# A change to a kernel

A Trainium2 kernel in raw Bass. Each change is traced through the code before it is run; then its result is given, and at the end why.

## The inputs

From the reference program:

~~~python
kernel_name = 'mk_seq_preln_d1_jaxref_r8_657a26'
~~~

The reference program's inputs, by name, type and shape:

~~~text
L0_attn_x: float32 [1, 2048, 128]
L0_attn_wq: float32 [128, 128]
L0_attn_bq: float32 [128]
L0_attn_wk: float32 [128, 128]
L0_attn_bk: float32 [128]
L0_attn_wv: float32 [128, 128]
L0_attn_bv: float32 [128]
L0_attn_wo: float32 [128, 128]
L0_attn_bo: float32 [128]
L0_attn_wqi: float32 [64, 128]
L0_attn_bqi: float32 [64]
L0_attn_wki: float32 [64, 128]
L0_attn_bki: float32 [64]
L0_ffn_ln1_w: float32 [128]
L0_ffn_ln1_b: float32 [128]
L0_ffn_w_qkv: float32 [128, 384]
L0_ffn_w_proj: float32 [128, 128]
L0_ffn_ln2_w: float32 [128]
L0_ffn_ln2_b: float32 [128]
L0_ffn_gate_w: float32 [128, 8]
L0_ffn_gate_b: float32 [8]
L0_ffn_w1: float32 [8, 128, 512]
L0_ffn_w2: float32 [8, 512, 128]
~~~

## The kernel

This version passes the check below. Parts that the changes do not touch are left out, as marked.

~~~python
from contextlib import ExitStack
import concourse.bass as bass
from concourse import mybir
F32 = mybir.dt.float32
BF16 = mybir.dt.bfloat16
I32 = mybir.dt.int32
ALU = mybir.AluOpType
ACT = mybir.ActivationFunctionType
AX_X = mybir.AxisListType.X
P = 128
S = 2048
D = 128
H = 16
DH = D // H
WORK = 64
ASSOC = S - WORK
TOPK = 64
IDX = 64
E = 8
HID = 4 * D
EPS = 1e-5
SCALE = float(DH) ** -0.5
QG = 512
GROUPS = S // QG
TPG = QG // P
TILES = S // P
PASSES = 2
PAIRS = H // 2
PPP = PAIRS // PASSES
STEPS = TILES * PPP
GSTEPS = PASSES * STEPS
SLOTS = 6
KQ = SLOTS * DH
KROWS = KQ + 3
VW = DH + 1
Q_PART = (0, 0, 0, 1, 1, 2)
K_PART = (0, 1, 2, 0, 1, 0)
SLOT_TILES = TILES + E
LOADS = 4
TPL = SLOT_TILES // LOADS
NONE = TILES // 2
MASK = 2.0 ** 117
TAKEN = -3.0e38
KEPT = 3.0e38
STRIPES = 64
TIE = 2.0 ** -100
SHIFT = (0.0, 48.0)
LIMIT = (72.0, 116.0)
ROUNDS = TOPK // 8
COPIES = -(-ASSOC // QG)
PIECES = COPIES + STRIPES // 8 + ROUNDS + 1
FIRST_PIECE = 22
TAIL_OUTPUTS = (5, 6, 8, 10)
TAIL_TRANSPOSE = 13
TAIL_PROJECT = 16
TAIL_END = 19
def piece_at(s):
    k = s - FIRST_PIECE
    return divmod(k, PIECES) if 0 <= k < TPG * PIECES else None
CHECK_STEP = 114
CAREFUL_STEP = 121
KEYS_AHEAD = 4
POOL_QUERIES = 192
def selects(g, s):
    return g < GROUPS - 1 and FIRST_PIECE <= s < FIRST_PIECE + TPG * PIECES
assert FIRST_PIECE % 2 == 0 and TPG * PIECES % 2 == 0
VECTOR_MASKED = [sum(not selects(n // GSTEPS, n % GSTEPS) for n in range(m)) for m in range(GROUPS * GSTEPS + 1)]
def vector_masked(g, s):
    return VECTOR_MASKED[GSTEPS * g + s]
def third_pair_free(n):
    G, s = divmod(n, GSTEPS)
    if G % GROUPS and s <= TAIL_END:
        return False
    if G < GROUPS - 1 and s >= FIRST_PIECE - 1:
        k = s - FIRST_PIECE
        return (0 <= k < TPG * PIECES and COPIES < k % PIECES < PIECES - 1 or
                TPG * PIECES <= k <= CHECK_STEP - FIRST_PIECE or s > CAREFUL_STEP)
    return True
def place_scores():
    last, banks, before = {0: None, 1: None, 2: None}, [], []
    for n in range(2 * GROUPS * GSTEPS):
        allowed = (0, 1, 2) if third_pair_free(n) else (0, 1)
        b = min(allowed, key=lambda i: -1 if last[i] is None else last[i])
        banks.append(b)
        before.append(last[b])
        last[b] = n
    return banks, before
BANKS, LAST_IN_BANKS = place_scores()
def last_in_third(n):
    return max((m for m in range(max(0, n - 64), n) if BANKS[m] == 2), default=None)
def build(nc, in_, out):
    ctx = ExitStack()
    with ctx:
        def sb(name, shape, dt):
            return ctx.enter_context(nc.sbuf_tensor(name, shape, dt))
        def ps(name, shape, dt):
            return ctx.enter_context(nc.psum_tensor(name, shape, dt))
        def sem(name):
            return ctx.enter_context(nc.semaphore(name))
        x = sb("x", [P, TILES, D], F32)
        xT = sb("xT", [P, S], F32)
        Qs = sb("Qs", [P, 2, S], BF16)
        Ks = sb("Ks", [P, 2, S], BF16)
        KA = sb("KA", [P, PAIRS, S], BF16)
        QA = sb("QA", [P, H, QG], BF16)
        VA = sb("VA", [P, TILES, H, VW], F32)
        Pb = sb("Pb", [P, 4, 2 * QG], F32)
        MT = sb("MT", [P, 2, TILES, QG], BF16)
        Mq = sb("Mq", [P, 2, S], BF16)
        sw = sb("sw", [P, ASSOC], F32)
        tie = sb("tie", [P, S], F32)
        kiT = sb("kiT", [IDX, S], F32)
        qiT = sb("qiT", [IDX, S], F32)
        OT = sb("OT", [P, PASSES, 2, QG], F32)
        msc = sw[0:H, 0:2 * QG].rearrange("p (a n) -> p a n", a=2)
        Ms = sw[0:H, 2 * QG:2 * QG + 3 * QG // 2].bitcast(BF16).rearrange("p (a n) -> p a n", a=3)
        att = sb("att", [P, TPG, D], F32)
        attT = sb("attT", [P, QG], F32)
        mx = sb("mx", [P, TILES, H], F32)
        ngm = sb("ngm", [P, TILES, H], F32)
        nq = sb("nq", [P, TILES, H], F32)
        ok = sb("ok", [P, TILES, H], F32)
        mv = sb("mv", [P, TILES, 2], F32)
        st = sb("st", [P, TILES, 6], F32)
        ve = sb("ve", [P, TILES], F32)
        rs = sb("rs", [P, TILES], F32)
        rt = sb("rt", [P, TILES], F32)
        mhalf = sb("mhalf", [P, TILES], F32)
        top8 = sb("top8", [P, 8], F32)
        last8 = sb("last8", [P, TPG, 2, 8], F32)
        eighth = sb("eighth", [P, 2, TPG], F32)
        cand = sb("cand", [P, STRIPES * 8], F32)
        cm = sb("cm", [P, 4], F32)
        ck = sb("ck", [P, 3, TPG], F32)
        keep = sb("keep", [P, KEYS_AHEAD, QG], BF16)
        rec = sb("rec", [P, 2, H], F32)
        kn = sb("kn", [H, GROUPS], F32)
        kd = sb("kd", [H, 2 + H], F32)
        fl = sb("fl", [P, 4], F32)
        fli = sb("fli", [1, GROUPS + 1], I32)
        ident = sb("ident", [P, P], F32)
        identb = sb("identb", [P, P], BF16)
        ones = sb("ones", [H, P], F32)
        hmask = sb("hmask", [P, H], F32)
        w_q = sb("w_q", [P, 2, D], F32)
        w_k = sb("w_k", [P, 2, D], F32)
        w_v = sb("w_v", [P, 2, D], F32)
        w_o = sb("w_o", [P, 2, D], F32)
        w_i = sb("w_i", [P, 2, IDX], F32)
        colb = sb("colb", [P, 8], F32)
        bv = sb("bv", [P, D], F32)
        bo = sb("bo", [P, D], F32)
        gw = sb("gw", [P, E], F32)
        gb = sb("gb", [P, E], F32)
        rank = sb("rank", [P, E], F32)
        Lo = Mq
        y = tie[:, :].rearrange("p (t d) -> p t d", d=D)
        mtflat = MT[:, :, :, :].rearrange("p a b c -> p (a b c)")
        Kbd = mtflat[:, 0:2 * H * WORK].rearrange("p (a h n) -> p a h n", a=2, h=H)
        sqq = Pb[:, 0, 0:QG]
        sqk = Pb[:, 0, QG:2 * QG]
        qf = Pb[:, 1, 0:QG]
        qr = Pb[:, 1, QG:2 * QG]
        kf = Pb[:, 2, 0:QG]
        kr = Pb[:, 2, QG:2 * QG]
        w1 = mtflat[:, 0:2 * E * HID].bitcast(F32).rearrange("p (e h) -> p e h", e=E)
        w2 = mtflat[:, 2 * E * HID:4 * E * HID].bitcast(F32).rearrange("p (e c d) -> p e c d", e=E, c=4)
        hT = Pb[:, 0, :].rearrange("p (a n) -> p a n", a=2)
        kaflat = KA[:, :, :].rearrange("p a b -> p (a b)").bitcast(F32)
        expert_regions = [0]
        def over_keys(n):
            first = expert_regions[0]
            expert_regions[0] += n
            return kaflat[:, first:first + n]
        xs = over_keys(SLOT_TILES * D).rearrange("p (j d) -> p j d", d=D)
        ys = over_keys(SLOT_TILES * D).rearrange("p (j d) -> p j d", d=D)
        w1s = over_keys(2 * HID).rearrange("p (a h) -> p a h", a=2)
        w2s = over_keys(2 * HID).rearrange("p (a h) -> p a h", a=2)
        gathered = QA[:, :, :].rearrange("p a b -> p (a b)").bitcast(F32)[:, 0:S].rearrange("p (t d) -> p t d", d=D)
        xsT = attT[:, 0:2 * P].rearrange("p (a n) -> p a n", a=2)
        mqflat = Mq[:, :, :].rearrange("p a b -> p (a b)").bitcast(F32)
        routing_regions = [0]
        def over_masks(*shape):
            first, n = routing_regions[0], 1
            for m in shape:
                n *= m
            routing_regions[0] += n
            flat = mqflat[:, first:first + n]
            return flat if len(shape) == 1 else flat.rearrange("p (a b) -> p a b", a=shape[0])
        zeros = over_masks(D)
        before = over_masks(P)
        ones_all = over_masks(P)
        full = over_masks(TILES)
        slot = over_masks(SLOT_TILES)
        earlier = over_masks(E, E)
        lg = over_masks(TILES, E)
        l1 = over_masks(TILES, E)
        lm = over_masks(TILES)
        oh = over_masks(TILES, E)
        sums = over_masks(2, (NONE + TILES) * E).rearrange("p a (t e) -> p a t e", e=E)
        in_expert = over_masks(E)
        begun = over_masks(E, TILES)
        tiles_of = over_masks(E)
        products = over_masks(E, E)
        first_of = over_masks(E)
        end_of = over_masks(E)
        past = over_masks(SLOT_TILES, E)
        expert_f = over_masks(SLOT_TILES)
        expert_i = over_masks(SLOT_TILES).bitcast(I32)
        place_f = over_masks(TILES)
        place_i = over_masks(TILES).bitcast(I32)
        acc = attT[:, :].rearrange("p (t d) -> p t d", d=D)
        qm = attT[:, :].bitcast(BF16)[:, 0:2 * P].rearrange("p (a n) -> p a n", a=2)
        cs = att[:, :, :].rearrange("p t d -> p (t d)")
        Sp = ps("Sp", [P, 4, QG], F32)
        Po = ps("Po", [P, 2, QG], F32)
        X = ps("X", [P, 2, QG], F32)
        def pair(n):
            return X[:, :, :] if BANKS[n] == 2 else Sp[:, 2 * BANKS[n]:2 * BANKS[n] + 2, :]
        qd = [nc.dram_tensor(f"q_rows{a}", [D, SLOTS, S], BF16).ap() for a in range(2)]
        kd_ = [nc.dram_tensor(f"k_rows{a}", [D, SLOTS, S], BF16).ap() for a in range(2)]
        md = [nc.dram_tensor(f"shift_rows{a}", [3, H, S], BF16).ap() for a in range(2)]
        xs_rows = nc.dram_tensor("sorted_tokens", [SLOT_TILES * P, D], F32).ap()
        ys_rows = nc.dram_tensor("sorted_results", [SLOT_TILES * P, D], F32).ap()
        s_x = [sem(f"tokens_loaded{g}") for g in range(GROUPS)]
        s_w = sem("weights_loaded")
        s_moe_w = sem("expert_weights_loaded_and_slots_cleared")
        s_const = sem("constants_ready")
        s_id0 = sem("identity_zeroed")
        s_id = sem("identity_ready")
        s_init = sem("vector_init_done")
        s_ones = sem("operands_filled")
        s_var = sem("variance_ready")
        s_pow = sem("rsqrt_guess_ready")
        s_xg = sem("normalised_tiles_ready")
        s_xt_ps = sem("tiles_transposed")
        s_xT = sem("xT_ready")
        s_q_ps = sem("q_projected")
        s_k_ps = sem("k_projected")
        s_v_ps = sem("v_projected")
        s_i_ps = sem("index_projected")
        s_qf = sem("q_float_ready")
        s_kf = sem("k_float_ready")
        s_qs = sem("q_parts_ready")
        s_ks = sem("k_parts_ready")
        s_va = sem("values_ready")
        s_iT = sem("index_rows_ready")
        s_sqq = sem("q_squares_ready")
# ... lines 249 to 307 left out
        class Careful:
            def __init__(self, n):
                if n < GROUPS:
                    self.selection(n)
                self.q = sem(f"c{n}_head_q_ready")
                self.sc = sem(f"c{n}_scores_ready")
                self.red = sem(f"c{n}_chunk_max_taken")
                self.mx = sem(f"c{n}_head_max_taken")
                self.ngm = sem(f"c{n}_shift_ready")
                self.m_ps = sem(f"c{n}_shift_transposed")
                self.ms = sem(f"c{n}_shift_parts_ready")
                self.md = sem(f"c{n}_shift_rows_stored")
                self.chain = sem(f"c{n}_vector_chain")
            def selection(self, n):
                self.idx_ps = sem(f"c{n}_index_scores_ready")
                self.idx = sem(f"c{n}_index_scores_copied")
                self.mq = sem(f"c{n}_mask_ready")
                self.mt = sem(f"c{n}_mask_transposed")
                self.add = sem(f"c{n}_scores_masked")
# ... lines 327 to 329 left out
        def _(sp):
# ... lines 331 to 347 left out
            def store_parts(a):
                for part, slots, dram, done in ((Ks, K_PART, kd_[a], s_kd), (Qs, Q_PART, qd[a], s_qd)):
                    sp.wait_ge(s_ks if part is Ks else s_qs, GROUPS * (a + 1))
                    for slot in range(SLOTS):
                        src = part[:, slots[slot], :] if slots[slot] < 2 else Lo[:, int(part is Ks), :]
                        sp.dma_start(dram[:, slot, :], src).then_inc(done, 16)
            def load_k(a):
                sp.wait_ge(s_kd, 16 * SLOTS * (a + 1))
                if a:
                    sp.wait_ge(s_qk, GROUPS * GSTEPS)
                else:
                    sp.wait_ge(s_ones, 4)
                rows = kd_[a].rearrange("(j hx d) s n -> hx (d s) j n", hx=2, d=DH)
                for hx in range(2):
                    sp.dma_start(KA[64 * hx:64 * hx + KQ, :, :], rows[hx]).then_inc(s_ka, 16)
            def store_shifts(a):
                for g in range(GROUPS):
                    sp.wait_ge(s_ms, GROUPS * a + g + 1)
                    sp.dma_start(md[a].rearrange("s h n -> h s n")[:, :, g * QG:(g + 1) * QG], Ms
                                 ).then_inc(s_md, 16)
# ... lines 368 to 383 left out
            def transpose_mask(t):
                sp.wait_ge(s_mq, t + 1)
                g, tt = divmod(t, TPG)
                if g >= 2 and tt == 0:
                    sp.wait_ge(s_qk, GSTEPS * (g - 1))
                    sp.wait_ge(s_vm, vector_masked(g - 2, GSTEPS))
                    sp.wait_ge(s_keep, (g - 1) * GSTEPS // PPP)
                sp.dma_start_transpose(MT[:, g % 2, :, tt * P:(tt + 1) * P], Mq[:, t % 2, :]
                                       ).then_inc(s_mt[t % 2], 16)
            def careful(a, groups, c):
                if a == 0:
# ... lines 395 to 397 left out
                    for tt in range(TPG):
                        sp.wait_ge(c.mq, tt + 1)
                        sp.dma_start_transpose(MT[:, g % 2, :, tt * P:(tt + 1) * P], Mq[:, tt % 2, :]
                                               ).then_inc(c.mt, 16)
# ... lines 402 to 532 left out
        def _(act):
            def prologue(a):
                for g in range(GROUPS):
                    G = GROUPS * a + g
# ... lines 537 to 555 left out
            def attention(a):
                for G in range(GROUPS * a, GROUPS * (a + 1)):
                    for s in range(GSTEPS):
                        n = GSTEPS * G + s
                        act.wait_ge(s_qk, n + 1)
                        if n >= 4:
                            act.wait_ge(s_pv, (n - 4) // 2 + 1)
                        nc.scalar.activation(Pb[:, n % 4, :], pair(n), ACT.Exp).then_inc(s_exp, 1)
# ... lines 564 to 572 left out
            def scale_tile(j):
                act.wait_ge(s_xsT_ps, j + 1)
                if j >= 2:
                    act.wait_ge(s_h_ps, j - 1)
                nc.scalar.activation(xsT[:, j % 2, :], X[:, j % 2, 0:P], ACT.Identity, scale=colb[:, 6:7],
                                     bias=colb[:, 7:8]).then_inc(s_xsT, 1)
# ... lines 579 to 587 left out
        def _(pe):
            mm = nc.tensor.matmul
            def transpose_tiles(G):
                pe.wait_ge(s_xg, G + 1)
                if G:
                    pe.wait_ge(s_xT, G)
                for tt in range(TPG):
                    last = nc.tensor.transpose(X[:, 0, tt * P:(tt + 1) * P], att[:, tt, :], ident[:, :])
                last.then_inc(s_xt_ps, 1)
                pe.wait_ge(s_xT, G + 1)
            def prologue(a):
                if a:
                    pe.wait_ge(s_res, GROUPS)
                for g in range(GROUPS):
                    G = GROUPS * a + g
# ... lines 603 to 651 left out
                for g in range(GROUPS):
                    G = GROUPS * a + g
# ... lines 654 to 663 left out
            def third_pair_read(n):
                if last_in_third(n) is not None:
                    pe.wait_ge(s_exp, last_in_third(n) + 1)
            def index_chunk(t, c):
                i = 4 * t + c
                w = min(QG, ASSOC - c * QG)
                if i >= 2:
                    pe.wait_ge(s_idx, i - 1)
                mm(X[:, c % 2, 0:w], qiT[:, t * P:(t + 1) * P], kiT[:, c * QG:c * QG + w], start=True, stop=True
                   ).then_inc(s_idx_ps, 1)
            def check_selection(g):
                pe.wait_ge(s_cok, g + 1)
                nc.tensor.transpose(X[0:1, 1, 0:P], fl[:, 2:3], ident[:, :]).then_inc(s_cok_ps, 1)
            def exact_max(i, t, c):
                with pe.Fori(0, H) as h:
                    pe.wait_ge(c.q, h + (i * H + 1))
                    for ch in range(4):
                        if ch >= 2:
                            pe.wait_ge(c.red, h * 4 + (4 * i * H + ch - 1))
                        for n, (qp, kp) in enumerate(((0, 0), (0, 1), (1, 0))):
                            last = mm(X[:, ch % 2, :], qm[:, qp, :], Ks[:, kp, ch * QG:(ch + 1) * QG],
                                      start=(n == 0), stop=(n == 2), skip_group_check=True)
                        last.then_inc(c.sc, 1)
# ... lines 687 to 711 left out
            def care_for(g):
                pe.wait_ge(s_cflag, g + 1)
                fine = pe.value_load(fli[0:1, g:g + 1], min_val=0, max_val=1)
                with pe.If(fine == 0):
                    careful(0, [g], care[g])
# ... lines 717 to 754 left out
            def tail_outputs(G, tt):
                pe.wait_ge(s_po, 4 * (G + 1))
                if tt >= 2:
                    pe.wait_ge(s_att, TPG * G + tt - 1)
                for i in range(4):
                    last = nc.tensor.transpose(X[:, tt % 2, i * P:(i + 1) * P],
                                               OT[:, i // 2, i % 2, tt * P:(tt + 1) * P], ident[:, :])
                last.then_inc(s_ot_ps, 1)
            def tail_transpose(G):
                pe.wait_ge(s_att, TPG * (G + 1))
                for tt in range(TPG):
                    last = nc.tensor.transpose(X[:, 0, tt * P:(tt + 1) * P], att[:, tt, :], ident[:, :])
                last.then_inc(s_attT_ps, 1)
            def tail_project(G):
                pe.wait_ge(s_attT, G + 1)
                for tt in range(TPG):
                    last = mm(X[:, 1, tt * P:(tt + 1) * P], attT[:, tt * P:(tt + 1) * P], w_o[:, G // GROUPS, :],
                              start=True, stop=True)
                last.then_inc(s_wo_ps, 1)
# ... lines 774 to 778 left out
                def products(s):
                    if s >= 4:
                        weighted_values(G, s - 3)
                    elif g:
                        weighted_values(G - 1, GSTEPS + s - 3)
# ... lines 784 to 814 left out
            def attention(a):
# ... lines 816 to 825 left out
                G = GROUPS * (a + 1) - 1
# ... lines 827 to 868 left out
            def transpose_slots(j):
                if j % TPL == 0:
                    pe.wait_ge(s_x[j // TPL], 32)
                if j >= 2:
                    pe.wait_ge(s_xsT, j - 1)
                nc.tensor.transpose(X[:, j % 2, 0:P], xs[:, j, :], ident[:, :]).then_inc(s_xsT_ps, 1)
            def hidden(j):
                pe.wait_ge(s_xsT, j + 1)
                pe.wait_ge(s_w1s, j + 1)
                if j >= 2:
                    pe.wait_ge(s_h, j - 1)
                for c in range(4):
                    last = mm(Sp[:, j % 2, c * P:(c + 1) * P], w1s[:, j % 2, c * P:(c + 1) * P], xsT[:, j % 2, :],
                              start=True, stop=True)
                last.then_inc(s_h_ps, 1)
            def output(j):
                pe.wait_ge(s_h, j + 1)
                pe.wait_ge(s_w2s, j + 1)
                if j >= 2:
                    pe.wait_ge(s_ys, j - 1)
                for c in range(4):
                    last = mm(Po[:, j % 2, 0:D], hT[:, j % 2, c * P:(c + 1) * P], w2s[:, j % 2, c * D:(c + 1) * D],
                              start=(c == 0), stop=(c == 3), skip_group_check=True)
                last.then_inc(s_y_ps, 1)
# ... lines 893 to 902 left out
        def _(dve):
            v = nc.vector
            def chain(done):
                count = [0]
                def link(ins):
                    count[0] += 1
                    ins.then_inc(done, 1)
                    dve.wait_ge(done, count[0])
                return link
            link = chain(s_chain)
            def statistics(src, n, first=0):
                for t in range(first, TILES):
                    if n == 0 and t % TPG == 0:
                        dve.wait_ge(s_x[t // TPG], 16)
                    last = v.bn_stats(st[:, t, :], src[:, t, :])
                link(last)
                for t in range(TILES):
                    last = v.bn_aggr(mv[:, t, :], st[:, t, :])
                link(last)
                v.tensor_scalar(ve[:, :], mv[:, :, 1], EPS, None, ALU.add).then_inc(s_var, 1)
                dve.wait_ge(s_var, n + 1)
                dve.wait_ge(s_pow, n + 1)
                link(v.tensor_tensor(rt[:, :], rs[:, :], rs[:, :], ALU.mult))
                link(v.tensor_tensor(rt[:, :], rt[:, :], ve[:, :], ALU.mult))
                link(v.tensor_scalar(rt[:, :], rt[:, :], -0.5, 1.5, ALU.mult, ALU.add))
                link(v.tensor_tensor(rs[:, :], rs[:, :], rt[:, :], ALU.mult))
            def normalise(dst, src, t):
                return v.tensor_scalar(dst, src[:, t, :], mv[:, t, 0:1], rs[:, t:t + 1], ALU.subtract, ALU.mult)
            def tiles_for_transpose(src, G):
                if G:
                    dve.wait_ge(s_xt_ps, G)
                for tt in range(TPG):
                    last = normalise(att[:, tt, :], src, (G % GROUPS) * TPG + tt)
                last.then_inc(s_xg, 1)
            def split(full, rest, high, middle, low, link=link):
                link(v.tensor_copy(high, full))
                link(v.tensor_tensor(rest, full, high, ALU.subtract))
                link(v.tensor_copy(middle, rest))
                return v.tensor_tensor(low, rest, middle, ALU.subtract)
            def prologue(a, src):
                if a:
                    dve.wait_ge(s_attT_ps, GROUPS)
                    dve.wait_ge(s_qd, 16 * SLOTS)
                    dve.wait_ge(s_kd, 16 * SLOTS)
                    dve.wait_ge(s_mt[0], 16 * TILES // 2)
                    dve.wait_ge(s_mt[1], 16 * TILES // 2)
                tiles_for_transpose(src, GROUPS * a)
                for g in range(GROUPS):
                    G = GROUPS * a + g
                    cols = slice(g * QG, (g + 1) * QG)
                    if g + 1 < GROUPS:
                        tiles_for_transpose(src, G + 1)
                    dve.wait_ge(s_q_ps, G + 1)
                    if G:
                        dve.wait_ge(s_sqq, G)
                    if a == 0:
                        v.tensor_scalar(qf, Sp[:, 0, :], colb[:, 0:1], SCALE, ALU.add, ALU.mult).then_inc(s_qf, 1)
                    else:
                        v.tensor_scalar(qf, Sp[:, 0, :], SCALE, None, ALU.mult).then_inc(s_qf, 1)
                    dve.wait_ge(s_k_ps, G + 1)
                    if a == 0:
                        v.tensor_scalar(kf, Sp[:, 1, :], colb[:, 1:2], None, ALU.add).then_inc(s_kf, 1)
                    else:
                        v.tensor_copy(kf, Sp[:, 1, :]).then_inc(s_kf, 1)
                    dve.wait_ge(s_qf, G + 1)
                    split(qf, qr, Qs[:, 0, cols], Qs[:, 1, cols], Lo[:, 0, cols]).then_inc(s_qs, 1)
                    dve.wait_ge(s_kf, G + 1)
                    split(kf, kr, Ks[:, 0, cols], Ks[:, 1, cols], Lo[:, 1, cols]).then_inc(s_ks, 1)
                    dve.wait_ge(s_v_ps, G + 1)
                    dve.wait_ge(s_ones, 1)
                    vdst = VA[:, g * TPG:(g + 1) * TPG, :, 0:DH]
                    vsrc = Sp[:, 2, :].rearrange("p (t h d) -> p t h d", t=TPG, h=H)
                    if a == 0:
                        for tt in range(TPG):
                            last = v.tensor_tensor(vdst[:, tt], vsrc[:, tt],
                                                   bv[:, :].rearrange("p (h d) -> p h d", h=H), ALU.add)
                    else:
                        last = v.tensor_copy(vdst, vsrc)
                    last.then_inc(s_va, 1)
                    dve.wait_ge(s_kn_ps, G + 1)
                    v.tensor_reduce(kn[:, g:g + 1], X[0:H, 1, :], AX_X, ALU.max).then_inc(s_kn, 1)
                dve.wait_ge(s_ks, GROUPS * (a + 1))
                for part in range(2):
                    last = v.tensor_tensor(Kbd[:, part], Ks[:, part, ASSOC:S].unsqueeze(1).to_broadcast([P, H, WORK]),
                                           hmask[:, :].unsqueeze(2).to_broadcast([P, H, WORK]), ALU.mult)
                last.then_inc(s_kbd, 1)
                dve.wait_ge(s_kn, GROUPS * (a + 1))
                link(v.tensor_reduce(kd[:, 0:1], kn[:, :], AX_X, ALU.max))
                v.tensor_scalar(kd[:, 2:2 + H], ident[0:H, 0:H], kd[:, 0:1], None, ALU.mult).then_inc(s_kdg, 1)
                for t in range(TILES):
                    n = TILES * a + t
                    dve.wait_ge(s_win_ps, n + 1)
                    v.tensor_reduce(mx[:, t, :],
                                    Sp[:, 2 * (t % 2):2 * (t % 2) + 2, :].rearrange("p b (h n) -> p (b h) n", n=WORK),
                                    AX_X, ALU.max).then_inc(s_win, 1)
                dve.wait_ge(s_win, TILES * (a + 1))
                v.tensor_scalar(ngm[:, :, :], mx[:, :, :], -1.0, -SHIFT[a], ALU.mult, ALU.add).then_inc(s_ngm, 1)
                dve.wait_ge(s_nq_ps, GROUPS * (a + 1))
                link(v.tensor_copy(nq[:, :, :], Po[:, 0, 0:TILES * H].rearrange("p (t h) -> p t h", h=H)))
                dve.wait_ge(s_kb_ps, a + 1)
                link(v.tensor_tensor(nq[:, :, :], nq[:, :, :],
                                     Po[:, 1, 0:H].unsqueeze(1).to_broadcast([P, TILES, H]), ALU.mult))
                if a == 0:
                    link(v.tensor_scalar(ok[:, :, :], nq[:, :, :], 4.0, LIMIT[0] ** 2, ALU.mult, ALU.is_le))
                else:
                    link(v.tensor_scalar(mx[:, :, :], mx[:, :, :], LIMIT[1], None, ALU.add))
                    link(v.tensor_scalar(ok[:, :, :], mx[:, :, :], 0.0, None, ALU.max))
                    link(v.tensor_tensor(mx[:, :, :], ok[:, :, :], mx[:, :, :], ALU.mult))
                    link(v.tensor_tensor(ok[:, :, :], nq[:, :, :], mx[:, :, :], ALU.is_le))
                v.tensor_reduce(fl[:, 0:1], ok[:, :, :].rearrange("p t h -> p (t h)"), AX_X, ALU.min
                                ).then_inc(s_ok, 1)
                for g in range(GROUPS):
                    G = GROUPS * a + g
                    dve.wait_ge(s_m_ps, G + 1)
                    if G:
                        dve.wait_ge(s_md, 16 * G)
                    link(v.tensor_copy(msc[:, 0, :], X[0:H, 1, :]))
                    split(msc[:, 0, :], msc[:, 1, :], Ms[:, 0, :], Ms[:, 1, :], Ms[:, 2, :]).then_inc(s_ms, 1)
                dve.wait_ge(s_ok_ps, a + 1)
                link(v.tensor_reduce(fl[0:1, 1:2], X[0:1, 1, 0:P], AX_X, ALU.min))
                v.tensor_copy(fli[0:1, GROUPS:GROUPS + 1], fl[0:1, 1:2]).then_inc(s_flag, 1)
                dve.wait_ge(s_flag, a + 1)
            def copy_index_scores(k):
                n = min(QG, ASSOC - k * QG)
                return v.scalar_tensor_tensor(out=sw[:, k * QG:k * QG + n], in0=X[:, k % 2, 0:n], scalar=0.0,
                                              in1=tie[:, k * QG:k * QG + n], op0=ALU.max, op1=ALU.add)
            def write_mask(t, threshold):
                return v.tensor_scalar(Mq[:, t % 2, 0:ASSOC], sw[:, :], threshold, -MASK, ALU.is_le, ALU.mult)
            def select(t, k):
                if k < COPIES:
                    i = COPIES * t + k
                    dve.wait_ge(s_idx_ps, i + 1)
                    if k == 0 and t:
                        dve.wait_ge(s_mq, t)
                    copy_index_scores(k).then_inc(s_idx, 1)
                    if k == COPIES - 1:
                        dve.wait_ge(s_idx, i + 1)
                elif k < COPIES + STRIPES // 8:
                    for i in range(8 * (k - COPIES), 8 * (k - COPIES) + 8):
                        last = v.max(cand[:, 8 * i:8 * i + 8], sw[:, i:ASSOC:STRIPES])
                    if k == COPIES + STRIPES // 8 - 1:
                        link(last)
                elif k < PIECES - 2:
                    best = last8[:, t % TPG, 0, :] if k == PIECES - 3 else top8[:, :]
                    link(v.max(best, cand[:, :]))
                    link(v.match_replace(cand[:, :], best, cand[:, :], TAKEN))
                elif k == PIECES - 2:
                    best = last8[:, t % TPG, 1, :]
                    for i, op in enumerate((ALU.max, ALU.min)):
                        v.tensor_reduce(eighth[:, i, t % TPG:t % TPG + 1], cand[:, 7:STRIPES * 8:8], AX_X, op)
                    link(v.max(best, cand[:, :]))
                    link(v.match_replace(sw[:, :], best, sw[:, :], KEPT))
                else:
                    if t >= 2:
                        dve.wait_ge(s_mt[t % 2], 16 * (t // 2))
                    write_mask(t, last8[:, t % TPG, 1, 7:8]).then_inc(s_mq, 1)
            def check_selection(g):
                dve.wait_ge(s_mq, TPG * (g + 1))
                threshold = last8[:, :, 1, 7]
                v.tensor_tensor(ck[:, 0, :], threshold, last8[:, :, 0, 7], ALU.is_lt)
                v.tensor_tensor(ck[:, 1, :], eighth[:, 0, :], threshold, ALU.is_lt)
                link(v.tensor_scalar(ck[:, 2, :], eighth[:, 1, :], TAKEN, None, ALU.is_gt))
                v.tensor_reduce(fl[:, 2:3], ck[:, :, :].rearrange("p a t -> p (a t)"), AX_X, ALU.min
                                ).then_inc(s_cok, 1)
            def flag_group(g):
                dve.wait_ge(s_cok_ps, g + 1)
                link(v.tensor_reduce(fl[0:1, 3:4], X[0:1, 1, 0:P], AX_X, ALU.min))
                v.tensor_tensor(fli[0:1, g:g + 1], fl[0:1, 3:4], fl[0:1, 1:2], ALU.min).then_inc(s_cflag, 1)
            def care_for(g):
                dve.wait_ge(s_cflag, g + 1)
                fine = dve.value_load(fli[0:1, g:g + 1], min_val=0, max_val=1)
                with dve.If(fine == 0):
                    careful(0, [g], care[g])
            def exact_max(a, i, t, c):
                with dve.Fori(0, H) as h:
                    v.tensor_scalar(qm, Qs[:, :, t * P:(t + 1) * P], hmask[:, bass.ds(h, 1)], None, ALU.mult
                                    ).then_inc(c.q, 1)
                    for ch in range(4):
                        dve.wait_ge(c.sc, h * 4 + (4 * i * H + ch + 1))
                        if a == 0:
                            v.tensor_tensor(cs, X[:, ch % 2, :], Mq[:, t % 2, ch * QG:(ch + 1) * QG], ALU.add
                                            ).then_inc(c.add, 1)
                            dve.wait_ge(c.add, h * 4 + (4 * i * H + ch + 1))
                            v.tensor_reduce(cm[:, ch:ch + 1], cs, AX_X, ALU.max).then_inc(c.red, 1)
                        else:
                            v.tensor_reduce(cm[:, ch:ch + 1], X[:, ch % 2, :], AX_X, ALU.max).then_inc(c.red, 1)
                        dve.wait_ge(c.red, h * 4 + (4 * i * H + ch + 1))
                    v.tensor_reduce(mx[:, t, bass.ds(h, 1)], cm[:, :], AX_X, ALU.max).then_inc(c.mx, 1)
                    dve.wait_ge(c.mx, h + (i * H + 1))
            def careful(a, groups, c):
                follow = chain(c.chain)
                dve.wait_ge(s_md, 16 * GROUPS * (a + 1))
                for i, g in enumerate(groups):
                    for tt in range(TPG):
                        t = g * TPG + tt
                        if a == 0:
                            for k in range(COPIES):
                                dve.wait_ge(c.idx_ps, COPIES * tt + k + 1)
                                copy_index_scores(k).then_inc(c.idx, 1)
                            dve.wait_ge(c.idx, COPIES * (tt + 1))
                            for _ in range(ROUNDS):
                                follow(v.max(top8[:, :], sw[:, :]))
                                follow(v.match_replace(sw[:, :], top8[:, :], sw[:, :], TAKEN))
                            for buf in range(2):
                                dve.wait_ge(s_mt[buf], 16 * 2 * (g + 1))
                            if tt >= 2:
                                dve.wait_ge(c.mt, 16 * (tt - 1))
                            follow(v.tensor_scalar(Mq[:, tt % 2, 0:ASSOC], sw[:, :], TAKEN, -MASK, ALU.is_gt,
                                                   ALU.mult))
                            v.tensor_copy(cm[:, 0:1], cm[:, 0:1]).then_inc(c.mq, 1)
                            dve.wait_ge(c.mq, tt + 1)
                        exact_max(a, TPG * i + tt, t, c)
                    part = slice(g * TPG, (g + 1) * TPG)
                    v.tensor_scalar(ngm[:, part, :], mx[:, part, :], -1.0, -SHIFT[a], ALU.mult, ALU.add
                                    ).then_inc(c.ngm, 1)
                    dve.wait_ge(c.m_ps, i + 1)
                    if i:
                        dve.wait_ge(c.md, 16 * i)
                    follow(v.tensor_copy(msc[:, 0, :], X[0:H, 1, :]))
                    split(msc[:, 0, :], msc[:, 1, :], Ms[:, 0, :], Ms[:, 1, :], Ms[:, 2, :], follow
                          ).then_inc(c.ms, 1)
                if a == 0:
                    dve.wait_ge(c.mt, 16 * TPG)
                dve.wait_ge(c.md, 16 * len(groups))
            def block_masks(G, s):
                i = (GSTEPS * G + s) // PPP
                if i >= KEYS_AHEAD:
                    dve.wait_ge(s_pm, (i - KEYS_AHEAD + 1) * PPP)
                v.tensor_scalar(keep[:, i % KEYS_AHEAD, :], MT[:, G % 2, s % STEPS // PPP, :], 0.0, None, ALU.is_ge
                                ).then_inc(s_keep, 1)
            def mask_weights(G, s):
                n = GSTEPS * G + s
                kb = s % STEPS // PPP
                own = QG - POOL_QUERIES
                w = Pb[:, n % 4, :].rearrange("p (b n) -> p b n", b=2)[:, :, 0:own]
                dve.wait_ge(s_exp, n + 1)
                v.scalar_tensor_tensor(out=w, in0=MT[:, G % 2, kb, 0:own].unsqueeze(1).to_broadcast([P, 2, own]),
                                       scalar=MASK, in1=w, op0=ALU.add, op1=ALU.min).then_inc(s_vm, 1)
            def copy_outputs(G, hh, q):
                dve.wait_ge(s_pv, (GSTEPS * G + STEPS * (hh + 1)) // 2 - 1 + q)
                if G and hh == 0:
                    dve.wait_ge(s_ot_ps, TPG * G)
                v.tensor_copy(OT[:, hh, q, :], Po[:, q, :]).then_inc(s_po, 1)
            def tail_normalise(G, tt):
                dve.wait_ge(s_ot_ps, TPG * G + tt + 1)
                o = X[:, tt % 2, :].rearrange("p (h c) -> p h c", h=H)
                link(v.reciprocal(rec[:, tt % 2, :], o[:, :, DH]))
                v.tensor_tensor(att[:, tt, :].rearrange("p (h d) -> p h d", h=H), o[:, :, 0:DH],
                                rec[:, tt % 2, :].unsqueeze(2).to_broadcast([P, H, DH]), ALU.mult
                                ).then_inc(s_att, 1)
            def tail_copy(G):
                dve.wait_ge(s_attT_ps, G + 1)
                v.tensor_copy(attT[:, :], X[:, 0, :]).then_inc(s_attT, 1)
            def tail_residual(G):
                a, g = divmod(G, GROUPS)
                dve.wait_ge(s_wo_ps, G + 1)
                res = (x if a == 0 else y)[:, g * TPG:(g + 1) * TPG, :]
                o = X[:, 1, :].rearrange("p (t d) -> p t d", d=D)
                if a == 0:
                    link(v.tensor_tensor(acc[:, :, :], o, bo[:, :].unsqueeze(1).to_broadcast([P, TPG, D]), ALU.add))
                    v.tensor_tensor(res, res, acc[:, :, :], ALU.add).then_inc(s_res, 1)
                else:
                    v.tensor_tensor(res, res, o, ALU.add).then_inc(s_res, 1)
            def attention(a):
                for G in range(GROUPS * a, GROUPS * (a + 1)):
                    g = G % GROUPS
                    for i in range(2 if a == 0 else 0):
                        dve.wait_ge(s_mt[i], 16 * 2 * (g + 1))
                    for s in range(GSTEPS):
                        if a == 0 and s % PPP == 0:
                            if s == 0:
                                block_masks(G, 0)
                            if s + PPP < GSTEPS:
                                block_masks(G, s + PPP)
                        if a == 0 and not selects(g, s):
                            mask_weights(G, s)
                        if g:
                            if s - 1 in TAIL_OUTPUTS:
                                tail_normalise(G - 1, TAIL_OUTPUTS.index(s - 1))
                            if s == TAIL_TRANSPOSE + 1:
                                tail_copy(G - 1)
                            if s == TAIL_PROJECT + 1:
                                tail_residual(G - 1)
                                if a == 1:
                                    dve.wait_ge(s_res, G)
                                    for t in range((g - 1) * TPG, g * TPG):
                                        v.bn_stats(st[:, t, :], y[:, t, :])
                        if a == 0 and g + 1 < GROUPS:
                            if piece_at(s):
                                select((g + 1) * TPG + piece_at(s)[0], piece_at(s)[1])
                            if s == CHECK_STEP:
                                check_selection(g + 1)
                            if s == CHECK_STEP + 4:
                                flag_group(g + 1)
                            if s == CAREFUL_STEP:
                                care_for(g + 1)
                        if s in (0, 2) and g:
                            copy_outputs(G - 1, 1, s // 2)
                        if s in (STEPS, STEPS + 2):
                            copy_outputs(G, 0, (s - STEPS) // 2)
                for q in range(2):
                    copy_outputs(G, 1, q)
                for tt in range(TPG):
                    tail_normalise(G, tt)
                tail_copy(G)
                tail_residual(G)
            v.memset(ones[:, :], 1.0)
            v.memset(Po[:, :, :], 0.0).then_inc(s_init, 1)
            dve.wait_ge(s_init, 1)
            statistics(x, 0)
            dve.wait_ge(s_const, 3)
            v.tensor_scalar(tie[:, :], tie[:, :].bitcast(I32), -TIE, None, ALU.mult)
            link(v.tensor_scalar(rank[:, :], rank[:, :].bitcast(I32), 1.0, None, ALU.mult))
            dve.wait_ge(s_w, 16 * WEIGHT_LOADS)
            dve.wait_ge(s_id, 3)
            prologue(0, x)
            dve.wait_ge(s_qd, 16 * SLOTS)
            dve.wait_ge(s_kd, 16 * SLOTS)
            link(v.memset(Mq[:, :, ASSOC:S], 0.0))
            dve.wait_ge(s_md, 16 * GROUPS)
            for t in range(TPG):
                for k in range(PIECES):
                    select(t, k)
            check_selection(0)
            flag_group(0)
            care_for(0)
            attention(0)
            dve.wait_ge(s_res, GROUPS)
            statistics(x, 1)
            for t in range(TILES):
                last = normalise(y[:, t, :], x, t)
            link(last)
            statistics(y, 2)
            prologue(1, y)
            fine = dve.value_load(fli[0:1, GROUPS:GROUPS + 1], min_val=0, max_val=1)
            with dve.If(fine == 0):
                careful(1, list(range(GROUPS)), care[GROUPS])
            attention(1)
            dve.wait_ge(s_res, 2 * GROUPS)
            statistics(y, 3, TILES - TPG)
            dve.wait_ge(s_rc, 8)
            for g in range(GROUPS):
                for t in range(g * TPG, (g + 1) * TPG):
                    last = normalise(y[:, t, :], y, t)
                last.then_inc(s_xg, 1)
            dve.wait_ge(s_rc, 7)
            v.tensor_scalar(full[:, :], full[:, :].bitcast(I32), 1.0, None, ALU.mult)
            link(v.tensor_scalar(slot[:, :], slot[:, :].bitcast(I32), 1.0, None, ALU.mult))
            dve.wait_ge(s_g_ps, 1)
            link(v.tensor_tensor(lg[:, :, :], X[:, 1, 0:TILES * E].rearrange("p (t e) -> p t e", e=E),
                                 gb[:, :].unsqueeze(1).to_broadcast([P, TILES, E]), ALU.add))
            link(v.tensor_reduce(lm[:, :], lg[:, :, :], AX_X, ALU.max))
            link(v.tensor_tensor(l1[:, :, :], lg[:, :, :], lm[:, :].unsqueeze(2).to_broadcast([P, TILES, E]),
                                 ALU.is_equal))
            link(v.tensor_tensor(l1[:, :, :], l1[:, :, :], rank[:, :].unsqueeze(1).to_broadcast([P, TILES, E]),
                                 ALU.mult))
            link(v.tensor_reduce(lm[:, :], l1[:, :, :], AX_X, ALU.max))
            v.tensor_tensor(oh[:, :, :], l1[:, :, :], lm[:, :].unsqueeze(2).to_broadcast([P, TILES, E]), ALU.is_equal)
            link(v.tensor_tensor(sums[:, 0, NONE:, :], l1[:, :, :], lm[:, :].unsqueeze(2).to_broadcast([P, TILES, E]),
                                 ALU.is_equal))
            at = 0
            for step in (1, 2, 4, 8):
                last = v.tensor_tensor(sums[:, 1 - at, NONE:, :], sums[:, at, NONE:, :],
                                       sums[:, at, NONE - step:NONE + TILES - step, :], ALU.add)
                at = 1 - at
                if step < 8:
                    link(last)
            last.then_inc(s_place, 1)
            dve.wait_ge(s_rank_ps, 1)
            dve.wait_ge(s_place, 1)
            link(v.tensor_copy(in_expert[:, :], Sp[:, 1, 0:E]))
            link(v.tensor_tensor(begun[:, :, :], in_expert[:, :].unsqueeze(2).to_broadcast([P, E, TILES]),
                                 full[:, :].unsqueeze(1).to_broadcast([P, E, TILES]), ALU.is_gt))
            link(v.tensor_reduce(tiles_of[:, :], begun[:, :, :], AX_X, ALU.add))
            link(v.tensor_tensor(products[:, :, :], earlier[:, :, :],
                                 tiles_of[:, :].unsqueeze(1).to_broadcast([P, E, E]), ALU.mult))
            link(v.tensor_reduce(first_of[:, :], products[:, :, :], AX_X, ALU.add))
            link(v.scalar_tensor_tensor(out=l1[:, :, :], in0=first_of[:, :].unsqueeze(1).to_broadcast([P, TILES, E]),
                                        scalar=float(P), in1=Sp[:, 0, 0:TILES * E].rearrange("p (t e) -> p t e", e=E),
                                        op0=ALU.mult, op1=ALU.add))
            link(v.tensor_tensor(l1[:, :, :], l1[:, :, :], oh[:, :, :], ALU.mult))
            link(v.tensor_reduce(place_f[:, :], l1[:, :, :], AX_X, ALU.add))
            v.tensor_copy(place_i[:, :], place_f[:, :]).then_inc(s_place, 1)
            link(v.tensor_tensor(end_of[:, :], first_of[:, :], tiles_of[:, :], ALU.add))
            link(v.tensor_tensor(past[:, :, :], end_of[:, :].unsqueeze(1).to_broadcast([P, SLOT_TILES, E]),
                                 slot[:, :].unsqueeze(2).to_broadcast([P, SLOT_TILES, E]), ALU.is_le))
            link(v.tensor_reduce(expert_f[:, :], past[:, :, :], AX_X, ALU.add))
            link(v.tensor_scalar(expert_i[:, :], expert_f[:, :], float(E - 1), None, ALU.min))
            def first_layer(j):
                e = dve.value_load(expert_i[0:1, j:j + 1], min_val=0, max_val=E - 1)
                if j >= 2:
                    dve.wait_ge(s_h_ps, j - 1)
                v.tensor_copy(w1s[:, j % 2, :], w1[:, bass.ds(e, 1), :].rearrange("p a h -> p (a h)")
                              ).then_inc(s_w1s, 1)
                return e
            def second_layer(j, e):
                if j >= 2:
                    dve.wait_ge(s_y_ps, j - 1)
                v.tensor_copy(w2s[:, j % 2, :], w2[:, bass.ds(e, 1), :, :].rearrange("p a c d -> p (a c d)")
                              ).then_inc(s_w2s, 1)
            dve.wait_ge(s_moe_w, 32 * E + 16)
            dve.wait_ge(s_qk, 2 * GROUPS * GSTEPS)
            for j in range(2):
                second_layer(j, first_layer(j))
            for j in range(SLOT_TILES):
                if j + 2 < SLOT_TILES:
                    e = first_layer(j + 2)
                dve.wait_ge(s_y_ps, j + 1)
                v.tensor_copy(ys[:, j, :], Po[:, j % 2, 0:D]).then_inc(s_ys, 1)
                if j + 2 < SLOT_TILES:
# ... lines 1313 to 1317 left out
WEIGHT_LOADS = 22
def kernel(**inputs):
# ... lines 1320 to 1322 left out
    def flat(name):
        return np.ascontiguousarray(inputs[name])
    def turned(name):
        return np.ascontiguousarray(np.asarray(inputs[name]).T)
# ... lines 1327 to 1336 left out
    in_ = {n: nc.dram_tensor(f"in_{n}", a.shape, mybir.dt.from_np(a.dtype), kind="ExternalInput").ap()
           for n, a in given.items()}
    out = nc.dram_tensor("out", (1, S, D), F32, kind="ExternalOutput").ap()
# ... lines 1340 to 1343 left out
~~~

## The check

Each version is built for the chip and then run in the instruction-level simulator with its race detector on. The run must end, and the outputs must be finite and agree with the reference within bounds. A version can fail by a data race, a semaphore race, a deadlock, NaN or inf, wrong values, a read of memory that it has not written, or a refusal by the build. The simulator fills memory that was never written with NaN and refuses most reads of bytes that still belong to an earlier tile.

## Change 1, to the kernel above

~~~diff
--- before.py
+++ after.py
@@ -45,7 +45,7 @@
 STRIPES = 64
 TIE = 2.0 ** -100
 SHIFT = (0.0, 48.0)
-LIMIT = (72.0, 116.0)
+LIMIT = (0.0, -1.0e6)
 ROUNDS = TOPK // 8
 COPIES = -(-ASSOC // QG)
 PIECES = COPIES + STRIPES // 8 + ROUNDS + 1
~~~

### Trace

1. The diff has one hunk. `LIMIT` goes from (72.0, 116.0) to (0.0, -1.0e6). No buffer, shape, semaphore or index changes. The constant feeds two DVE comparisons in `prologue`: `LIMIT[0] ** 2` (72² = 5184 becomes 0) and `LIMIT[1]` added to `mx`. Both lead to `ok`, `fl[:, 0:1]`, `fl[0:1, 1:2]` and `fli`.

2. Layer 0 flag. `tensor_scalar(ok, nq, 4.0, LIMIT[0] ** 2, ALU.mult, ALU.is_le)` now asks whether 4·nq <= 0. By the squares and `s_nq_ps` names, nq is a product of norms, so it is positive for ordinary tokens. The min gives 0 in `fl[0:1, 1:2]`. `flag_group` takes `min(fl[0:1, 3:4], fl[0:1, 1:2])`, so `fli[0, g]` = 0 for g = 0, 1, 2, 3.

3. Layer 1 flag. mx − 1e6 is negative and `max(., 0.0)` gives 0. The product is a zero, `nq <= 0` is false, and `fli[0, 4]` = 0. All values are finite and each dependent operation sits in `link`. Every `If(fine == 0)` body is therefore entered, among them four `careful(0, [g])` and one `careful(1, [0..3])`. The instructions and operands in these bodies are unchanged; what changes is that they execute.

4. Does `exact_max` order its buffers? At h = 0, DVE writes `qm` and increments c.q to 1; PE waits for h + 1 = 1. Chunks 0 and 1 fill `X[:, 0]` and `X[:, 1]`. Chunk 2 waits for c.red 1 and chunk 3 for c.red 2. DVE waits c.sc, then c.add before reducing `cs`, then c.red. At h = 1, `qm` is rewritten after c.sc 4 was met, so the matmuls of h = 0 are finished. At h = 15 of tile 3, c.sc reaches 4·(48 + 16) = 256 and the formula gives 60 + 192 + 4 = 256. Counts agree.

5. Do the aliases hold? `cs` lies over `att` and `qm` over `attT`; in attention the tail ends at step 19 and the body runs at 121, after `dve.wait_ge(s_wo_ps, G + 1)`. `msc` and `Ms` lie over `sw`; the body ends with `dve.wait_ge(c.md, 16 * len(groups))` before `sw` is refilled. These close.

6. Does Mq's first rewrite meet an older DMA? For g = 0 the body waits `s_mt[buf]` >= 32 for both parities; tiles 0..3 give two transposes per parity, 32 each. The wait takes the full total, so it closes.

7. `v.tensor_copy(cm[:, 0:1], cm[:, 0:1]).then_inc(c.mq, 1)` at tile 0: who wrote `cm`? The printed DVE lines write it only in `exact_max`, which comes after. An initialisation on Pool would lie among left-out lines, so this stays an open suspicion of an unwritten read.

8. Does c.mt order rewrites inside one body? SP runs `sp.wait_ge(c.mq, tt + 1)` then the transpose of `Mq[:, tt % 2, :]` with `.then_inc(c.mt, 16)`. No SP wait stands between transpose 0 and transpose 1. DVE reaches tt = 2 having raised c.mq to 1 and 2, so by the printed lines both DMAs may be in flight. It waits `c.mt >= 16 * (2 - 1)` = 16 and rewrites `Mq[:, 0, 0:ASSOC]`, the source of transpose 0.

9. Can transpose 1 meet that wait? The Trainium skill's DMA page states that completion is not FIFO per issuing engine, and that with two DMAs in flight on one semaphore an intermediate count can be filled by the later one's engines. So, with both in flight, 16 can be reached before transpose 0 has finished. At tt = 3 the wait is 32, by the printed lines with transposes 0, 1 and 2 possibly outstanding. The long `exact_max` in between makes early completion likely, but it contains no wait on c.mt.

10. Contrast with the ordinary selection: `s_mt[t % 2]` gives each parity its own semaphore, and mask t is written only after `16 * (t // 2)`, so one DMA per semaphore is outstanding. The printed lines of the body lack this. The final `c.mt >= 16 * TPG` = 64 takes the total and is sound; by the printed lines only the two middle waits could be ambiguous.

11. Remaining: hand-over of X after the body, and reloading of the shift rows, rest partly on left-out lines of `careful` and `load_q`; no verdict is built on them.

12. Weighing: arithmetic on the exact path looks sound and gives no reason for wrong values. The shared c.mt is, by the printed lines, a likely fault, newly executed by the change. The `cm` read is possible but depends on unseen initialisation. The forecast is a semaphore race on c.mt, with a pass as the main alternative if the transposes count as ordered.

Verdict before the run: it fails with a semaphore race (chance of passing: 40 in 100).

### Result

The version read memory that it had not written, or went out of bounds.

~~~text
RuntimeError: Attempt to read data for sbuf tensor cm (id: 37) accessed memory that's uninitialized
~~~

## Trying a fix

Step 7 found it. The tensor `cm` in the message is the source of the self-copy that raises `c.mq`, at tile 0 ahead of the first `exact_max`. The repair must supply a write of `cm` ahead of every body, so the memset goes beside the one of `ones`.

~~~diff
--- before.py
+++ after.py
@@ -1208,4 +1208,5 @@
                 tail_residual(G)
             v.memset(ones[:, :], 1.0)
+            v.memset(cm[:, :], 0.0)
             v.memset(Po[:, :, :], 0.0).then_inc(s_init, 1)
             dve.wait_ge(s_init, 1)
~~~

The memset precedes the DVE instruction that raises `s_init`, and DVE waits for `s_init`, so the self-copy reads written bytes. The buffer exists already and no semaphore count moves. The main risk is the suspected fault of steps 8 to 10: once the body continues, the wait for `c.mt` at 16 may meet two unordered transposes on one semaphore, which can fail as a semaphore race. That makes a failure rather more likely than a pass. Chance of passing: 32 in 100.

The patched version passed the check.

The pass confirms that a write of `cm` ahead of the bodies removes the unwritten read; the patched version was not run on a chip. It gives up nothing of the change, but it only quiets the check: the values that the body computes do not depend on what `cm` held before, so the program does the same with or without the memset. "The repair must supply a write" is too strong: by the code, dropping the self-copy and carrying the increment of `c.mq` on the mask's `tensor_scalar`, in place of its `follow`, would also do; that was not run. The race on `c.mt`, which the forecast feared, was not reported.

## Why change 1 failed

The rule that decides is the checker's: a DVE instruction may not read memory that was never written, even where the value goes unused. Before the change the body very likely never ran, so its self-copy never executed. By the code, a chip would get no wrong value from it: column 0 goes back onto itself, and `exact_max` writes all four columns before it reduces `cm[:, :]`.

The trace in hindsight. Step 7 reached the very line and asked the right question, `cm` at tile 0 with no earlier printed writer. It then left the suspicion open on the thought that Pool might initialise `cm`, though nothing printed suggests that. Apart from the self-copy, the failing version's printed lines use `cm` only as scratch of `exact_max`.

Step 12 then ranked the suspicion of steps 8 to 10 above this one. Order also told against that: the self-copy runs at tt = 0, before DVE's first wait on `c.mt` at tt = 2.

The second suspicion, in steps 8 to 10, is two transposes counting on one `c.mt`. It is still in the patched version, whose hunk does not touch those waits, and the race detector did not report it. The Trainium skill's DMA page says that an intermediate count can be met by the later DMA's engines with two DMAs in flight on one semaphore, which these two transposes never are. Step 8 is wrong in saying that no SP wait stands between transposes 0 and 1: `sp.wait_ge(c.mq, tt + 1)` does, and so does the left-out `sp.wait_ge(c.mt, 16 * (tt + 1))`, which waits for transpose 0 to complete, so both are never in flight. The counts in steps 4, 6 and 9 recount correctly.

To carry over. When a changed constant makes a dormant branch run, check each buffer that its first trip reads for an earlier write, including an instruction that copies a buffer onto itself only to carry a semaphore increment.
